# A change to a kernel

A Trainium2 kernel in raw Bass. Each change is traced through the code before it is run; then its result is given, and at the end why.

## The kernel

This version passes the check below. Parts that the changes do not touch are left out, as marked.

~~~python
from contextlib import ExitStack
import numpy as np
import concourse.bass as bass
from concourse import mybir
ALU = mybir.AluOpType
ACT = mybir.ActivationFunctionType
AX = mybir.AxisListType
F32 = mybir.dt.float32
F16 = mybir.dt.float16
F32R = mybir.dt.float32r
BF16 = mybir.dt.bfloat16
U8 = mybir.dt.uint8
# ... lines 13 to 15 left out
B, S, D = 2, 512, 512
NT = B * S // P
KD = D // P
QT = S // P
# ... lines 20 to 22 left out
DQK = 128
KVH = 4
REP = H // KVH
DV = D // H
# ... lines 27 to 33 left out
XS = 2.0 ** 5
WS = 2.0 ** 8
PS_ = 2.0 ** 10
# ... lines 37 to 39 left out
def need(engine, sem, value):
    if isinstance(value, int) and value <= 0:
        return
    engine.wait_ge(sem, value)
# ... lines 44 to 52 left out
class Core:
    def __init__(self, nc, ctx, inputs, out):
# ... lines 55 to 60 left out
        self.ident = self.sb(ctx, "ident", [P, P], F32)
# ... lines 62 to 67 left out
        self.values = (nc.dram_tensor("values_hi", [B, CT * P, H * (DV + 1)], F16, kind="Internal").ap(),
                       nc.dram_tensor("values_lo", [B, CT * P, D], F16, kind="Internal").ap())
        self.rows = nc.dram_tensor("rows", [B * S, D], F32, kind="Internal").ap()
# ... lines 71 to 101 left out
class Norm:
    LATE = 3
    def __init__(self, c, ctx, ready, banks, to=None, norm=True, X=None, store=False):
# ... lines 105 to 159 left out
    def low(self, dve, t):
        part = (slice(None), slice(None), slice(t * P, (t + 1) * P))
        dve.wait_ge(self.xt_hi, t + 1)
        self.c.nc.vector.scalar_tensor_tensor(out=self.XTl[part], in0=self.bank(t).rearrange("p (k q) -> p k q", k=KD),
                                              scalar=self.scale, in1=plain(self.XTh[part]), op0=ALU.mult,
                                              op1=ALU.subtract).then_inc(self.xt_lo, 1)
# ... lines 166 to 192 left out
class GateInput:
# ... lines 194 to 201 left out
    def load(self, sp):
        sp.dma_start(self.w32[:], self.wg.rearrange("(k p) n -> p k n", p=P)).then_inc(self.arrived, 16)
        sp.dma_start(self.bb[:], self.bias.partition_broadcast(P)).then_inc(self.arrived, 16)
    def split(self, dve):
# ... lines 206 to 208 left out
        self.c.nc.vector.tensor_tensor(self.wl[:], self.w32[:], plain(self.wh[:]), ALU.subtract).then_inc(self.parts, 1)
class Gate:
# ... lines 211 to 214 left out
        self.XTh, self.XTl, _ = c.wide
# ... lines 216 to 233 left out
        of = self.inputs[r]
# ... lines 235 to 256 left out
    def choose(self, dve, r):
# ... lines 258 to 274 left out
        v.tensor_tensor(E[:], G[:], over_e(m), ALU.subtract).then_inc(self.shifted, 1)
# ... lines 276 to 286 left out
class RouterInput:
# ... lines 288 to 294 left out
        self.before32, self.before, self.ones = sb("before32", [P, P + NT + 1]), sb("before", [P, P], BF16), sb("ones", [P, P], BF16)
        self.arrived = ctx.enter_context(c.nc.semaphore("route_arrived"))
        self.parts = ctx.enter_context(c.nc.semaphore("route_parts"))
    def load(self, sp):
        c = self.c
        sp.dma_start(self.w32[:], self.wg.rearrange("(k p) n -> p k n", p=P)).then_inc(self.arrived, 16)
        sp.dma_start(self.bb[:], self.bias.partition_broadcast(P)).then_inc(self.arrived, 16)
        sp.dma_start(self.sel_b[:], self.selection.partition_broadcast(P)).then_inc(self.arrived, 16)
        sp.dma_start(self.below[:], c.inp["c_below"].partition_broadcast(P)).then_inc(self.arrived, 16)
        sp.dma_start(self.small[:], c.inp["c_small"].partition_broadcast(P)).then_inc(self.arrived, 16)
        sp.dma_start(self.before32[:], c.inp["c_before"]).then_inc(self.arrived, 16)
    def split(self, dve):
# ... lines 307 to 310 left out
        nc.vector.scalar_tensor_tensor(out=self.wl[:], in0=self.w32[:], scalar=WS, in1=self.wh[:],
                                       op0=ALU.mult, op1=ALU.subtract).then_inc(self.parts, 1)
        nc.vector.tensor_copy(self.before[:], self.before32[:, 0:P]).then_inc(self.parts, 1)
        nc.vector.memset(self.ones[:], 1.0).then_inc(self.parts, 1)
class Router:
# ... lines 316 to 323 left out
        self.c, self.of = c, of
        self.wh, self.wl, self.bb, self.sel_b, self.below = of.wh, of.wl, of.bb, of.sel_b, of.below
        self.small, self.before, self.ones = of.small, of.before, of.ones
# ... lines 327 to 334 left out
        self.slot, self.order = sb("slot", [P, NT, n]), sb("order", [P, NT, n])
# ... lines 336 to 353 left out
        self.tokens, self.to = sb("tokens", [P, TILES], U32), sb("to", [P, TILES], U32)
# ... lines 355 to 359 left out
        self.ring, self.due = sb("ring", [1, TILES], I32), sb("due", [1, TILES], I32)
# ... lines 361 to 429 left out
    def select(self, dve):
# ... lines 431 to 433 left out
        over = lambda a: a[:].unsqueeze(2).broadcast_to([P, NT, n])
# ... lines 435 to 441 left out
        v.tensor_tensor(E[:], G[:], over(m), ALU.subtract).then_inc(self.shifted, 1)
# ... lines 443 to 529 left out
    def weigh(self, dve):
        v, n, E, m = self.c.nc.vector, self.Q, self.E, self.m
        link = lambda i: self.link(dve, i)
        over = lambda a: a[:].unsqueeze(2).broadcast_to([P, NT, n])
# ... lines 534 to 547 left out
        v.tensor_tensor(low, self.share[:], high, ALU.subtract).then_inc(self.weighed, 1)
# ... lines 549 to 552 left out
class SharedFront:
# ... lines 554 to 563 left out
    def load(self, sp, i, stack):
        sp.dma_start(self.staged(stack).rearrange("p (k n) -> p k n", k=KD),
                     self.dram[i][NE - 1].rearrange("(k p) n -> p k n", p=P)).then_inc(self.arrived[i], 16)
# ... lines 567 to 571 left out
    def split_lo(self, dve, i, stack):
        dve.wait_ge(self.hi, i + 1)
        self.c.nc.vector.scalar_tensor_tensor(out=self.part(2 * i + 1), in0=self.staged(stack), scalar=WS, in1=self.part(2 * i),
                                              op0=ALU.mult, op1=ALU.subtract).then_inc(self.ready, 1)
def phase_ffn1(c, W, gate, shared, **end):
# ... lines 577 to 580 left out
    with ExitStack() as ctx:
# ... lines 582 to 619 left out
        def _(sp):
            for w in w_in:
                sp.sem_inc(w, 16)
            for n in range(2, LOADS):
                if n == 3:
                    sp.dma_start(c.rows.rearrange("(t p) d -> p t d", p=P), c.X[:]).then_inc(rows_stored, 16)
# ... lines 626 to 830 left out
        def _(dve):
            def split_lo(n):
# ... lines 833 to 835 left out
                nc.vector.scalar_tensor_tensor(out=flat(WB[:, slot, 2 * i + 1]), in0=flat(st[:, n % 2]), scalar=WS,
                                               in1=flat(WB[:, slot, 2 * i]), op0=ALU.mult, op1=ALU.subtract).then_inc(w_ready, 1)
# ... lines 838 to 843 left out
            def shared_low(b, m):
                dve.wait_ge(gh_done, before_shared(b * KD + m) + 1)
                nc.vector.tensor_tensor(Gl[:, m, :], g32[:], Gh[:, m, :], ALU.subtract).then_inc(gl_done, 1)
            def x_low(j):
                dve.wait_ge(x_hi, j + 1)
                nc.vector.scalar_tensor_tensor(out=tl[:, j % 2], in0=c.PS[:, XTU, :].rearrange("p (k q) -> p k q", k=KD),
                                               scalar=XS, in1=th[:, j % 2], op0=ALU.mult, op1=ALU.subtract).then_inc(x_lo, 1)
            def g_low(j):
                part = (slice(None), slice(None), slice((j % 2) * P, (j % 2 + 1) * P))
                dve.wait_ge(gh_done, KD + j + 1)
                nc.vector.tensor_tensor(Gl[part], c.PS[:, TG, :].rearrange("p (k q) -> p k q", k=KD), Gh[part],
                                        ALU.subtract).then_inc(gl_done, 1)
# ... lines 856 to 905 left out
class ExpertWeights:
# ... lines 907 to 927 left out
    def load(self, sp, n, e):
        for i in range(3):
            need(sp, self.w_lo, self.CH * (n - 1) + self.LAST[i])
            src = (self.dram[i][e].rearrange("(k p) n -> p k n", p=P) if isinstance(e, int) else
                   self.dram[i][bass.ds(e, 1)].rearrange("e (k p) n -> p (e k) n", p=P))
            sp.dma_start(self.stage[i][:], src).then_inc(self.w_in[i], 16)
# ... lines 934 to 940 left out
    def split_lo(self, pool, n, q):
        for ch in range(self.CH):
            pool.wait_ge(self.w_hi, self.CH * n + ch + 1)
            self.c.nc.gpsimd.tensor_tensor(self.piece(self.low[q], ch), self.piece(self.stage, ch),
                                           plain(self.piece(self.high[q], ch)), ALU.subtract).then_inc(self.w_lo, 1)
def phase_ffn0(c, W, weights, gates, Y, front, **end):
    nc = c.nc
    XTh, XTl, _ = c.wide
# ... lines 949 to 952 left out
    N = ROUNDS * NE
    BR = 72
    with ExitStack() as ctx:
# ... lines 956 to 1018 left out
        def _(pool):
            def body(n, q, more):
                for m in (0, 2):
                    pool.wait_ge(g_hi, UP * n + m + 1)
                    nc.gpsimd.tensor_tensor(at(Gl, m), g32[:, m, :], plain(at(Gh, m)), ALU.subtract).then_inc(g_lo, 1)
# ... lines 1024 to 1044 left out
        def _(pe):
# ... lines 1046 to 1051 left out
            def up(n, q, ms):
                pe.wait_ge(w_lo, CH * n + LAST[0])
                for m in ms:
                    b, mt = divmod(m, M0)
# ... lines 1056 to 1062 left out
            def second(n, q):
                pe.wait_ge(w_lo, CH * n + LAST[1])
                for m in range(UP):
                    b, mt = divmod(m, M0)
# ... lines 1067 to 1219 left out
        def _(dve):
            def split_bias():
# ... lines 1222 to 1224 left out
                nc.vector.tensor_tensor(bd[64:BR], bd32[64:BR], plain(bd[64:BR]), ALU.subtract).then_inc(bd_lo, 1)
            def h_part(n, m):
                dve.wait_ge(h_hi, UP * n + m + 1)
                nc.vector.tensor_tensor(at(Hl, m), h32[:, m, :], plain(at(Hh, m)), ALU.subtract).then_inc(h_lo, 1)
            def turned_w(r):
                dve.wait_ge(wt_hi, 2 * (r + 1))
                nc.vector.tensor_tensor(WT[32:32 + NE].rearrange("e t p -> e (t p)"),
                                        c.PS[0:NE, 4:6, :].rearrange("e a b -> e (a b)"),
                                        plain(WT[0:NE]).rearrange("e t p -> e (t p)"), ALU.subtract).then_inc(wt_lo, 1)
            def g_parts(n):
                for m in range(UP):
# ... lines 1236 to 1240 left out
                    if m % 2 == 1:
                        dve.wait_ge(g_hi, k + 1)
                        nc.vector.tensor_tensor(at(Gl, m), g32[:, m, :], plain(at(Gh, m)),
                                                ALU.subtract).then_inc(g_lo_dve, 1)
# ... lines 1245 to 1309 left out
class Attn1Front:
    GH = 4
# ... lines 1312 to 1328 left out
    def load(self, sp, g, i):
        for h in range(self.GH):
            cols = slice(h * DQK, (h + 1) * DQK)
            head = self.dram[i][self.GH * g + h] if isinstance(g, int) else self.dram[i][bass.ds(self.GH * g + h, 1)]
            if i < 3:
                pat = "(k p) e -> p k e" if isinstance(g, int) else "o (k p) e -> p (o k) e"
                sp.dma_start(self.stage[i][:, :, cols], head.rearrange(pat, p=P)).then_inc(self.w_in[i], 16)
            else:
                pat = "e d -> e d" if isinstance(g, int) else "o e d -> e (o d)"
                sp.dma_start(self.stage[i][:, h, :], head.rearrange(pat)).then_inc(self.w_in[i], 16)
# ... lines 1339 to 1342 left out
    def weight_hi(self, dve, g, i):
        dve.wait_ge(self.w_in[i], 16 * self.GH * (g + 1))
        self.c.nc.vector.tensor_scalar(self.high[i][:], self.stage[i][:], WS, None, ALU.mult).then_inc(self.w_hi, 1)
    def weight_hi_act(self, act, i):
        act.wait_ge(self.w_in[i], 16 * self.GH)
        act.wait_ge(self.w_hi, i)
        self.c.nc.scalar.activation(self.high[i][:], self.stage[i][:], ACT.Copy, scale=WS).then_inc(self.w_hi, 1)
    def weight_lo(self, dve, g, i):
        dve.wait_ge(self.w_hi, 4 * g + i + 1)
        flat = lambda a: a[:].rearrange("p k n -> p (k n)")
        self.c.nc.vector.scalar_tensor_tensor(out=flat(self.low[i]), in0=flat(self.stage[i]), scalar=WS, in1=flat(self.high[i]),
                                              op0=ALU.mult, op1=ALU.subtract).then_inc(self.w_lo, 1)
# ... lines 1355 to 1363 left out
    def v_low(self, dve, g, t, bank):
        dve.wait_ge(self.v_hi, NT * g + t + 1)
        self.c.nc.vector.scalar_tensor_tensor(out=self.Vl[:, t, :], in0=self.c.PS[:, bank, :], scalar=1.0 / WS,
                                              in1=self.Vh[:, t, :], op0=ALU.mult, op1=ALU.subtract).then_inc(self.v_lo, 1)
class Cross1Front:
    GS = 4
    R = 3 * DV
    MS = 32.0
    def __init__(self, c, ctx):
# ... lines 1373 to 1376 left out
        KS, QS, Vh, Vl, self.tri, self.triT = Region(c, c.nc.sbuf_usable_end // 32 * 32 - size, size).place(names)
        self.KS, self.QS, self.Vh, self.Vl = [KS], [QS], [Vh], [Vl]
        sem = lambda name: ctx.enter_context(c.nc.semaphore(f"cross1_{name}"))
        self.stack_in = [sem(f"stack{g}_in") for g in range(B * H // self.GS)]
        self.values_in = [sem(f"values{b}_in") for b in range(B)]
    def load_keys(self, sp, g):
        b, h4 = divmod(g, H // self.GS)
        for n, part in enumerate((0, 1, 0)):
            src = self.c.ctxT[part][b].rearrange("(k f p) s -> f p k s", f=4, p=DV)[h4]
            sp.dma_start(self.KS[g][n * DV:(n + 1) * DV], src).then_inc(self.stack_in[g], 16)
        sp.dma_start(self.KS[g][self.R:self.R + 2].rearrange("p h s -> p (h s)").bitcast(F32),
                     self.c.inp["c_shift"]).then_inc(self.stack_in[g], 16)
    def load_queries(self, sp, g):
        b, h4 = divmod(g, H // self.GS)
        rows = slice(h4 * DV, (h4 + 1) * DV)
        for n, part in enumerate((self.c.XTh, self.c.XTh, self.c.XTl)):
            sp.dma_start(self.QS[g][n * DV:(n + 1) * DV], part[rows, :, b * S:(b + 1) * S]).then_inc(self.stack_in[g], 16)
    def load_values(self, sp, b):
        for part, to in zip(self.c.values, (self.Vh[b][:].rearrange("p t h e -> p t (h e)"), self.Vl[b][:])):
            sp.dma_start(to, part[b].rearrange("(t p) n -> p t n", p=P)).then_inc(self.values_in[b], 16)
def phase_attn1(c, front, cross, **end):
    nc = c.nc
    GH = 4
    NG = H // GH
    U = GH * B
    EARLY = NT - 2
    SC = 1.0 / float(np.sqrt(DQK)) / (XS * XS)
    FAR = 3.0e38
    with ExitStack() as ctx:
        sb = lambda name, shape, dt: c.sb(ctx, name, shape, dt)
        sem = lambda name: c.sem(ctx, name)
        front.stage.append(sb("stage3", [P, KD, GH * DQK], F32))
        front.high.append(sb("wh3", [P, KD, GH * DQK], F16))
        front.low.append(sb("wl3", [P, KD, GH * DQK], F16))
# ... lines 1411 to 1420 left out
        Zh = sb("Zh", [P, GH, B * S], F16)
        Zl = sb("Zl", [P, GH, B * S], F16)
# ... lines 1423 to 1428 left out
        s_done, max_done = sem("s_done"), sem("max_done")
        exp_done, inv_done, norm_done = sem("exp_done"), sem("inv_done"), sem("norm_done")
        t_done, pt_hi, pt_lo = sem("t_done"), sem("pt_hi"), sem("pt_lo")
        z_done, z_act, z_lo = sem("z_done"), sem("z_act"), sem("z_lo")
# ... lines 1433 to 1436 left out
        def _(sp):
            def load(g):
                for i in range(4):
                    need(sp, w_lo, 4 * (g - 1) + i + 1)
                    front.load(sp, g, i)
            sp.dma_start(bq[:], c.inp["attn1_bT"]).then_inc(bias_in, 16)
            sp.dma_start(causal[:], c.inp["c_causal"]).then_inc(causal_in, 16)
            front.load(sp, 0, 3)
            cross.load_values(sp, 0)
            cross.load_keys(sp, 0)
            with sp.Fori(1, NG) as g:
                load(g)
            sp.wait_ge(norm.xt_lo, QT)
            cross.load_queries(sp, 0)
            norm.store(sp)
        @block.gpsimd
        def _(pool):
            def z_part(g, u, uu):
                hh, b = divmod(uu, B)
                to = slice(b * S, (b + 1) * S)
                pool.wait_ge(z_act, 2 * u + 2)
                nc.gpsimd.tensor_tensor(Zl[:, hh, to], z32[:, uu % 2, :], Zh[:, hh, to], ALU.subtract).then_inc(z_lo, 1)
# ... lines 1459 to 1468 left out
        def _(pe):
            def qk(g, u, uu, j):
                hh, b = divmod(uu, B)
# ... lines 1472 to 1475 left out
                for k in range(KD):
                    w = slice(hh * DQK, (hh + 1) * DQK)
# ... lines 1478 to 1481 left out
            def scores(u, uu, qt):
# ... lines 1483 to 1485 left out
                need(pe, max_done, QT * u + qt - 1)
                w = (qt + 1) * P
                out = c.PS[:, 2 + qt % 2, 0:w]
                tok = slice(qt * P, (qt + 1) * P)
                products(pe, out, (Qh[:, q, 0, tok], Ql[:, q, 0, tok]),
                         (Qh[:, q, 1, 0:w], Ql[:, q, 1, 0:w])).then_inc(s_done, 1)
            def turn(u, half):
                for qt in (2 * half, 2 * half + 1):
                    pe.wait_ge(norm_done, QT * u + qt + 1)
                    need(pe, pt_lo, QT * u + qt - 1)
                    for kt in range(qt + 1):
                        last = pe.transpose(c.PS[:, 4 + qt % 2, kt * P:(kt + 1) * P], Pr[:, qt, kt * P:(kt + 1) * P],
                                            c.ident[:])
                    last.then_inc(t_done, 1)
            def values(u, uu):
                hh, b = divmod(uu, B)
# ... lines 1502 to 1504 left out
                for kt in range(KD):
                    v = slice(hh * DQK, (hh + 1) * DQK)
                    last = products(pe, c.PS[:, 6 + q, kt * P:S], (Vh[:, b * QT + kt, v], Vl[:, b * QT + kt, v]),
                                    (PTh[:, q, kt, kt * P:S], PTl[:, q, kt, kt * P:S]),
                                    start=(kt == 0), stop=(kt == KD - 1))
                last.then_inc(z_done, 1)
# ... lines 1511 to 1517 stand in the diff
                    pe.wait_ge(qk_act, 4 * U * (g + 1))
                else:
# ... lines 1520 to 1525 stand in the diff
                if isinstance(g, int) and g == NG - 1 and t >= 3:
                    if t == 3:
                        pe.wait_ge(max_done, QT * U * NG)
                    norm.pe_step(pe, t - 1)
            def v_tile(g, t):
                if t < 2:
# ... lines 1532 to 1584 left out
        def _(act):
            def head_bias(i, g, hh):
                return bq[:, i, GH * g + hh:GH * g + hh + 1] if isinstance(g, int) else bq[:, i, bass.ds(GH * g + hh, 1)]
# ... lines 1588 to 1597 left out
            def z_out(g, u, uu):
                hh, b = divmod(uu, B)
                act.wait_ge(z_done, u + 1)
                need(act, z_lo, u - 1)
# ... lines 1602 to 1604 left out
                nc.scalar.activation(z32[:, uu % 2, :], c.PS[:, 6 + uu % 2, :], ACT.Identity,
                                     bias=head_bias(2, g, hh), scale=1.0 / PS_).then_inc(z_act, 1)
                nc.scalar.activation(Zh[:, hh, b * S:(b + 1) * S], c.PS[:, 6 + uu % 2, :], ACT.Identity,
                                     bias=head_bias(2, g, hh), scale=1.0 / PS_).then_inc(z_act, 1)
# ... lines 1609 to 1612 left out
            def exp(u, uu, qt):
                i = (uu % 2) * QT + qt
                w = (qt + 1) * P
                act.wait_ge(max_done, QT * u + qt + 1)
                nc.scalar.activation(Pr[:, qt, 0:w], Pr[:, qt, 0:w], ACT.Exp, bias=nbias[:, i:i + 1],
                                     scale=-1.0, accum_out=rsum[:, i:i + 1]).then_inc(exp_done, 1)
            def turned(u, uu, qt):
# ... lines 1620 to 1622 left out
                nc.scalar.activation(PTh[:, uu % 2, 0:qt + 1, qt * P:(qt + 1) * P],
                                     c.PS[:, 4 + qt % 2, 0:(qt + 1) * P].rearrange("p (k q) -> p k q", q=P),
                                     ACT.Copy, scale=PS_).then_inc(pt_hi, 1)
# ... lines 1626 to 1659 left out
        def _(dve):
            def qk_lo_part(u, uu, j):
                q = uu % 2
                dve.wait_ge(qk_act, 4 * u + 2 * j + 2)
                nc.vector.tensor_tensor(Ql[:, q, j, :], q32[:, q, j, :], Qh[:, q, j, :], ALU.subtract).then_inc(qk_lo, 1)
# ... lines 1665 to 1693 left out
            def maximum(u, uu, qt):
# ... lines 1695 to 1700 left out
                nc.vector.tensor_tensor_reduce(out=Pr[:, qt, 0:w], in0=c.PS[:, 2 + qt % 2, 0:w], in1=causal[:, S - w:S],
                                               scale=-SC, scalar=FAR, op0=ALU.add, op1=ALU.min,
                                               accum_out=nbias[:, i:i + 1]).then_inc(max_done, 1)
            def turned(u, uu, qt):
                dve.wait_ge(pt_hi, QT * u + qt + 1)
                part = (slice(None), uu % 2, slice(0, qt + 1), slice(qt * P, (qt + 1) * P))
                nc.vector.scalar_tensor_tensor(
                    out=PTl[part], in0=c.PS[:, 4 + qt % 2, 0:(qt + 1) * P].rearrange("p (k q) -> p k q", q=P),
                    scalar=PS_, in1=PTh[part], op0=ALU.mult, op1=ALU.subtract).then_inc(pt_lo, 1)
# ... lines 1710 to 1755 left out
            nc.vector.tensor_copy(cross.triT[:], front.triT32[:]).then_inc(const_done, 1)
            nc.vector.tensor_copy(cross.tri[:], front.tri32[:]).then_inc(const_done, 1)
# ... lines 1758 to 1762 left out
class Cross0Front:
    PIECES = 4
    W = S2 // PIECES
    def __init__(self, c, ctx):
# ... lines 1767 to 1773 left out
        self.piece_in, self.m_in = [sem(f"piece{q}_in") for q in range(2)], sem("m_in")
        self.ct_hi, self.ct_lo, self.m_done = sem("ct_hi"), sem("ct_lo"), sem("m_done")
    def load(self, sp, i):
        b, n = divmod(i, self.PIECES)
        need(sp, self.ct_lo, KD * (i - 1))
        src = self.c.inp["ctxT"][b][:, n * self.W:(n + 1) * self.W].rearrange("(k p) s -> p k s", p=P)
        sp.dma_start(self.stage[i % 2][:], src).then_inc(self.piece_in[i % 2], 16)
    def load_mask(self, sp):
        sp.dma_start(self.m32[:], self.c.inp["mask"].partition_broadcast(P)).then_inc(self.m_in, 16)
    def part(self, parts, i, k):
        b, n = divmod(i, self.PIECES)
        rows = slice(None) if k is None else slice(k, k + 1)
        return parts[b][:, rows, n * self.W:(n + 1) * self.W], self.stage[i % 2][:, rows, :]
    def split_hi(self, act, i, k=None):
        act.wait_ge(self.piece_in[i % 2], 16 * (i // 2 + 1))
        high, stage = self.part(self.high, i, k)
        self.c.nc.scalar.activation(high, stage, ACT.Copy, scale=XS).then_inc(self.ct_hi, KD if k is None else 1)
    def split_lo(self, dve, i, k=None):
        dve.wait_ge(self.ct_hi, KD * (i + 1) if k is None else KD * i + k + 1)
        high, _ = self.part(self.high, i, k)
        low, stage = self.part(self.low, i, k)
        self.c.nc.vector.scalar_tensor_tensor(out=low, in0=stage, scalar=XS, in1=high, op0=ALU.mult,
                                              op1=ALU.subtract).then_inc(self.ct_lo, KD if k is None else 1)
    def mask_row(self, dve, b):
        dve.wait_ge(self.m_in, 16)
# ... lines 1799 to 1802 left out
def phase_attn0(c, after, **end):
    nc = c.nc
    U = REP * B
    N = KVH * U
    SC = 1.0 / float(np.sqrt(DQK)) / (XS * XS)
# ... lines 1808 to 1842 left out
        b, hh = divmod(tl, REP + 1)
        return g, b, hh
    with ExitStack() as ctx:
# ... lines 1846 to 1873 left out
        s_done, max_done, exp_done = sem("s_done"), sem("max_done"), sem("exp_done")
# ... lines 1875 to 1893 left out
        def _(sp):
            def load(g):
                need(sp, w_lo, (REP + 1) * g)
                sp.dma_start(wk32[:], c.inp["attn0_wk"][g].rearrange("(k p) n -> p k n", p=P)).then_inc(wk_in, 16)
                sp.dma_start(wq32[:], c.inp["attn0_wq"][g].rearrange("(k p) n -> p k n", p=P)).then_inc(wq_in, 16)
# ... lines 1899 to 1910 left out
            sp.dma_start(c.ident[:], c.inp["c_ident"]).then_inc(ident_in, 16)
# ... lines 1912 to 1927 left out
        def _(pool):
# ... lines 1929 to 1936 left out
            def low(n):
# ... lines 1938 to 1941 left out
                nc.gpsimd.tensor_tensor(lo, r32[:, n % 2, :], hi, ALU.subtract).then_inc(r_lo, 1)
# ... lines 1943 to 1952 left out
        def _(pe):
# ... lines 1954 to 1996 left out
            def turn_z(t):
# ... lines 1998 to 2000 left out
                if t == QT:
                    pe.wait_ge(z_out, N)
                    pe.wait_ge(max_done, QT * N)
# ... lines 2004 to 2069 left out
        def _(act):
# ... lines 2071 to 2081 left out
            def exp(u, qt):
                i = (u % 2) * QT + qt
                w = SP0[qt]
                act.wait_ge(max_done, QT * u + qt + 1)
                nc.scalar.activation(Pr[:, u % 2, qt, 0:w], Pr[:, u % 2, qt, 0:w], ACT.Exp, bias=nbias[:, i:i + 1],
                                     scale=-1.0).then_inc(exp_done, 1)
            def turned(u, j):
# ... lines 2089 to 2092 left out
                nc.scalar.activation(PTh[:, u % 2, first:last], c.PS[:, 4 + (NTU * u + j) % 2, 0:last - first],
                                     ACT.Copy, scale=PS_).then_inc(pt_hi, 1)
# ... lines 2095 to 2154 left out
        def _(dve):
# ... lines 2156 to 2161 left out
            def weights_low(g, hh):
                src = wk32[:] if hh == 0 else wq32[:, :, (hh - 1) * DQK:hh * DQK]
                dve.wait_ge(w_hi, (REP + 1) * g + hh + 1)
                nc.vector.scalar_tensor_tensor(out=wl[:, g % 2, hh], in0=src, scalar=WS, in1=wh[:, g % 2, hh],
                                               op0=ALU.mult, op1=ALU.subtract).then_inc(w_lo, 1)
# ... lines 2167 to 2171 left out
            def maximum(u, qt):
# ... lines 2173 to 2176 left out
                nc.vector.tensor_tensor_reduce(out=Pr[:, u % 2, qt, 0:SP0[qt]], in0=score_bank(u, qt)[:, 0:SP0[qt]],
                                               in1=mask[:, part], scale=-SC, scalar=FAR, op0=ALU.add, op1=ALU.min,
                                               accum_out=nbias[:, i:i + 1]).then_inc(max_done, 1)
            def turned(u, j):
                dve.wait_ge(pt_hi, NTU * u + j + 1)
                first, last = turn_columns(j)
                nc.vector.scalar_tensor_tensor(
                    out=PTl[:, u % 2, first:last], in0=c.PS[:, 4 + (NTU * u + j) % 2, 0:last - first], scalar=PS_,
                    in1=PTh[:, u % 2, first:last], op0=ALU.mult, op1=ALU.subtract).then_inc(pt_lo, 1)
# ... lines 2186 to 2197 left out
            def output_weights_low(k):
                dve.wait_ge(wo_hi, k + 1)
                nc.vector.scalar_tensor_tensor(out=wol[:, k, :], in0=wo32[:, k, :], scalar=WS, in1=woh[:, k, :],
                                               op0=ALU.mult, op1=ALU.subtract).then_inc(wo_lo, 1)
# ... lines 2202 to 2204 left out
            def z_part(t):
                part = (slice(None), slice(None), slice(t * P, (t + 1) * P))
                dve.wait_ge(zt_hi, t + 1)
                nc.vector.scalar_tensor_tensor(out=ZTl[part], in0=c.PS[:, z_turn_bank(t), :].rearrange("p (k q) -> p k q", k=KD),
                                               scalar=XS, in1=ZTh[part], op0=ALU.mult, op1=ALU.subtract).then_inc(zt_lo, 1)
            def turned_input(i):
                part = (slice(None), slice(None), slice(i * PIECE, (i + 1) * PIECE))
                dve.wait_ge(x_hi, i + 1)
                nc.vector.scalar_tensor_tensor(out=c.XTl[part], in0=xT[part], scalar=XS, in1=c.XTh[part],
                                               op0=ALU.mult, op1=ALU.subtract).then_inc(x_parts, 1)
            def value_part(t):
                dve.wait_ge(v_hi, t + 1)
                nc.vector.scalar_tensor_tensor(out=Vl[:, t, :, 0:DV],
                                               in0=c.PS[:, 4 + t % 4, 0:KVH * DV].rearrange("p (g e) -> p g e", g=KVH),
                                               scalar=1.0 / WS, in1=Vh[:, t, :, 0:DV], op0=ALU.mult,
                                               op1=ALU.subtract).then_inc(v_lo, 1)
# ... lines 2221 to 2232 left out
            nc.vector.scalar_tensor_tensor(out=wvl[:], in0=wv32[:], scalar=WS, in1=wvh[:],
                                           op0=ALU.mult, op1=ALU.subtract).then_inc(wv_lo, 1)
# ... lines 2235 to 2253 left out
            nc.vector.tensor_copy(c.identb[:], c.ident[:]).then_inc(ident_done, 1)
# ... lines 2255 to 2300 left out
def phase_cross0(c, weights, front, **end):
    nc = c.nc
    SC = 1.0 / float(np.sqrt(D)) / (XS * XS)
    NC = B * CT
    with ExitStack() as ctx:
# ... lines 2306 to 2324 left out
        s_done, max_done, bias_done = sem("s_done"), sem("max_done"), sem("bias_done")
# ... lines 2326 to 2336 left out
        def _(sp):
            tiles = c.inp["ctx"].rearrange("b (t p) d -> p (b t) d", p=P)
            def load(i):
                sp.dma_start(C32[:, 2 * i:2 * i + 2, :], tiles[:, 2 * i:2 * i + 2, :]).then_inc(c_in[i], 16)
# ... lines 2341 to 2376 left out
        def _(pe):
            def scores(t):
# ... lines 2379 to 2382 left out
                for half in range(2):
                    bank = c.PS[:, 2 * (t % 2) + half, :]
                    keys = slice(half * 512, half * 512 + 512)
# ... lines 2386 to 2390 left out
            def turn(t):
                pe.wait_ge(exp_done, t + 1)
                need(pe, pt_lo, t)
                for k in range(CT):
                    last = pe.transpose(c.PS[:, 4 + k // 4, (k % 4) * P:(k % 4 + 1) * P], Pr[:, t % 2, k * P:(k + 1) * P],
                                        c.ident[:])
# ... lines 2397 to 2419 left out
        def _(act):
# ... lines 2421 to 2426 left out
            for t in range(NT):
# ... lines 2428 to 2430 left out
                nc.scalar.activation(Pr[:, q, :], c.PS[:, 2 * q:2 * q + 2, :].rearrange("p a b -> p (a b)"), ACT.Exp,
                                     bias=nbias[:, q:q + 1], scale=SC, accum_out=rsum[:, q:q + 1]).then_inc(exp_done, 1)
# ... lines 2433 to 2436 left out
                nc.scalar.activation(PTh[:, q, :], c.PS[:, 4:6, :].rearrange("p a b -> p (a b)"), ACT.Copy,
                                     scale=PS_).then_inc(pt_hi, 1)
# ... lines 2439 to 2451 left out
        def _(dve):
            def context_low(t):
                dve.wait_ge(c_hi, t + 1)
                nc.vector.scalar_tensor_tensor(out=Cl[:, t, :], in0=C32[:, t, :], scalar=XS, in1=Ch[:, t, :],
                                               op0=ALU.mult, op1=ALU.subtract).then_inc(c_lo, 1)
            def maximum(t):
                q = t % 2
                dve.wait_ge(s_done, t + 1)
                nc.vector.tensor_reduce(nmax[:, q:q + 1], c.PS[:, 2 * q:2 * q + 2, :], AX.XY, ALU.max,
                                        negate=True).then_inc(max_done, 1)
                dve.wait_ge(max_done, t + 1)
                nc.vector.tensor_scalar(nbias[:, q:q + 1], nmax[:, q:q + 1], SC, None, ALU.mult).then_inc(bias_done, 1)
# ... lines 2464 to 2470 left out
            for t in range(NT):
# ... lines 2472 to 2479 left out
                nc.vector.scalar_tensor_tensor(out=PTl[:, q, :], in0=c.PS[:, 4:6, :].rearrange("p a b -> p (a b)"),
                                               scalar=PS_, in1=PTh[:, q, :], op0=ALU.mult, op1=ALU.subtract).then_inc(pt_lo, 1)
# ... lines 2482 to 2484 left out
                if t == 0:
                    nc.vector.tensor_reduce(valid[:], m8, AX.X, ALU.max).then_inc(v_done, 1)
                    dve.wait_ge(v_done, 1)
                    nc.vector.tensor_scalar(valid[:], valid[:], 1.0 / (PS_ * XS), None, ALU.mult).then_inc(v_done, 1)
# ... lines 2489 to 2505 left out
            for t in range(NT):
                norm.low(dve, t)
def phase_cross1(c, cross, shared, **end):
    nc = c.nc
    SC = 1.0 / float(np.sqrt(DV)) / (XS * XS)
    OFF = S2 - S
    K0 = OFF // P
# ... lines 2513 to 2518 stand in the diff
    ON_POOL = (0, 2, 4, 6, 7)
    with ExitStack() as ctx:
        sb = lambda name, shape, dt: c.sb(ctx, name, shape, dt)
        sem = lambda name: c.sem(ctx, name)
        for g in range(1, N // GS):
            cross.KS.append(sb(f"KS{g}", [P, GS, S2], F16))
            cross.QS.append(sb(f"QS{g}", [P, GS, S], F16))
        for b in range(1, B):
            cross.Vh.append(sb(f"Vh{b}", [P, CT, H, DV + 1], F16))
            cross.Vl.append(sb(f"Vl{b}", [P, CT, D], F16))
        KS, QS, Vh, Vl, tri, triT = cross.KS, cross.QS, cross.Vh, cross.Vl, cross.tri, cross.triT
        P32 = sb("P32", [P, SLOTS, S], F32)
        M = sb("M", [P, N // GS, GS, QT], F32)
        mt = sb("mt", [GS * QT, P], F32)
        mh, ml = sb("mh", [GS * QT, P], F16), sb("ml", [GS * QT, P], F16)
# ... lines 2534 to 2536 left out
        s_done, max_done = sem("s_done"), sem("max_done")
        m_turned, m_shift, m_hi, m_lo, m_in = sem("m_turned"), sem("m_shift"), sem("m_hi"), sem("m_lo"), sem("m_in")
# ... lines 2539 to 2544 left out
        def head(n):
            b, i = divmod(n, H)
            return b, i // GS + 4 * (i % GS), n // GS, i % GS
        def wait_lo(engine, n, kt):
            on_pool = kt in ON_POOL
            mine = [k for k in range(CT) if (k in ON_POOL) == on_pool]
            engine.wait_ge(lo_pool if on_pool else lo_dve, len(mine) * n + mine.index(kt) + 1)
        def first_query(kt):
            return max(kt - K0, 0) * P
        def z_bank(n):
# ... lines 2555 to 2563 stand in the diff
            ops.tensor_tensor(PTl[:, (CT * n + kt) % RING, cols], P32[:, (CT * n + kt) % SLOTS, cols], PTh[:, (CT * n + kt) % RING, cols],
# ... lines 2565 to 2585 stand in the diff
                    shared.load(sp, i, KS[1 + i])
            norm.store(sp)
        @block.gpsimd
        def _(pool):
            def add(n):
                b, h, _, _ = head(n)
                pool.wait_ge(z_out, n + 1)
# ... lines 2593 to 2601 left out
        def _(pe):
            def max_tile(n, qt):
                _, _, g, h = head(n)
                i = QT * n + qt
                if qt == 0 and h == 0:
                    pe.wait_ge(cross.stack_in[g], 16 * 7)
                need(pe, max_done, i - 1)
                w = OFF + (qt + 1) * P
                lhs = QS[g][0:R, h, qt * P:(qt + 1) * P]
                pe.matmul(c.PS[:, 2 * (i % 2), :], lhs, KS[g][0:R, h, 0:512], start=True, stop=True)
                pe.matmul(c.PS[:, 2 * (i % 2) + 1, 0:w - 512], lhs, KS[g][0:R, h, 512:w], start=True, stop=False,
# ... lines 2613 to 2627 stand in the diff
                last = pe.matmul(bank[:, q0:S], KS[g][0:R + 2, h, kt * P:(kt + 1) * P], QS[g][0:R + 2, h, q0:S],
                                 start=True, stop=(kt < K0), skip_group_check=True)
                if kt >= K0:
                    last = pe.matmul(bank[:, q0:q0 + P], c.identb[:], triT[:], start=False, stop=True,
                                     skip_group_check=True)
                last.then_inc(e_done, 1)
            def value_tile(n, kt):
                b, h, _, _ = head(n)
                wait_lo(pe, n, kt)
                if kt == 0:
# ... lines 2638 to 2644 stand in the diff
                    pe.matmul(z_bank(n)[:, qt, :], PTh[:, slot, q], hi, start=(kt == 0 and qt == 0), stop=False,
                              skip_group_check=True)
                    pe.matmul(z_bank(n)[:, qt, 0:DV], PTh[:, slot, q], lo, start=False, stop=False,
                              skip_group_check=True)
# ... lines 2649 to 2669 stand in the diff
        @block.scalar
        def _(act):
            for n in range(N):
                for kt in range(CT):
                    i = CT * n + kt
                    cols = slice(first_query(kt), S)
                    act.wait_ge(e_done, i + 1)
                    if i >= SLOTS:
                        wait_lo(act, *divmod(i - SLOTS, CT))
                    need(act, z_done, i + 1 - RING)
                    nc.scalar.activation(P32[:, i % SLOTS, cols], c.PS[:, 4 + i % 2, cols], ACT.Exp, scale=SC)
                    nc.scalar.activation(PTh[:, i % RING, cols], c.PS[:, 4 + i % 2, cols], ACT.Exp,
                                         scale=SC).then_inc(exp_done, 1)
# ... lines 2683 to 2689 left out
                    norm.high(act, t)
        @block.vector
        def _(dve):
            def max_tile(n, qt):
                i = QT * n + qt
                w = OFF + (qt + 1) * P
                dve.wait_ge(s_done, i + 1)
# ... lines 2697 to 2711 stand in the diff
                nc.vector.reciprocal(rinv[:, n % 2].unsqueeze(2), z_bank(n)[:, :, DV:ZW]).then_inc(inv_done, 1)
# ... lines 2713 to 2722 stand in the diff
                    i, lo = divmod(n - (N - 5), 2)
                    if n == N - 5:
                        dve.wait_ge(z_done, CT * H)
                    (shared.split_lo if lo else shared.split_hi)(dve, i, KS[1 + i])
# ... lines 2727 to 2738 stand in the diff
                    for t in range(QT):
                        norm.factors(dve, t)
            for t in range(QT):
                norm.low(dve, t)
            for t in range(QT, NT):
                norm.moments(dve, t)
                if t > QT:
# ... lines 2746 to 2749 left out
def mixture_and_attention(c, W, context, cross):
    with ExitStack() as ctx:
# ... lines 2752 to 2754 left out
        phase_cross0(c, weights, context, to=c.wide)
# ... lines 2756 to 2759 left out
        phase_attn1(c, front, cross)
def decoder(nc, inputs, out, phases):
    ctx = ExitStack()
    with ctx:
# ... lines 2764 to 2768 left out
        context, cross = Cross0Front(c, ctx), Cross1Front(c, ctx)
        for p in phases:
            p(c, W, context, cross)
PHASES = [
    lambda c, W, context, cross: phase_attn0(c, context),
    mixture_and_attention,
    lambda c, W, context, cross: phase_cross1(c, cross, c.shared),
    lambda c, W, context, cross: phase_ffn1(c, W, c.route, c.shared, store=True),
]
def constants():
# ... lines 2779 to 2784 left out
    out = {
# ... lines 2786 to 2792 left out
        "c_shift": np.full((2, Cross1Front.GS * S2), -Cross1Front.MS, np.float16).view(np.float32),
# ... lines 2794 to 2833 left out
def kernel(**inputs):
# ... lines 2835 to 2838 left out
    dram = {
        k: nc.dram_tensor(f"in_{k}", a.shape, mybir.dt.from_np(a.dtype), kind="ExternalInput").ap()
# ... lines 2841 to 2846 left out
~~~

## The check

Each version is built for the chip and then run in the instruction-level simulator with its race detector on. The run must end, and the outputs must be finite and agree with the reference within bounds. A version can fail by a data race, a semaphore race, a deadlock, NaN or inf, wrong values, a read of memory that it has not written, or a refusal by the build. The simulator fills memory that was never written with NaN and refuses most reads of bytes that still belong to an earlier tile.

## Change 1, to the kernel above

~~~diff
--- before.py
+++ after.py
@@ -1511,7 +1511,7 @@
             def output(g, t):
                 if t == 0:
                     pe.wait_ge(w_lo, 4 * g + 4)
-                    pe.wait_ge(z_lo, U * g + U - 1)
+                    pe.wait_ge(z_lo, U * g + U - 3)
                 if t == QT:
                     pe.wait_ge(z_lo, U * (g + 1))
                 if t < 2:
@@ -1520,6 +1520,8 @@
                     pe.wait_ge(added, NT * g + t - 1)
                 tok = slice(t * P, (t + 1) * P)
                 for hh in range(GH):
+                    if t == 0 and hh == GH - 1:
+                        pe.wait_ge(z_lo, U * g + U - 1)
                     last = products(pe, c.PS[:, t % 2, :], (Zh[:, hh, tok], Zl[:, hh, tok]),
                                     (wh[3][:, hh, :], wl[3][:, hh, :]), start=(hh == 0), stop=(hh == GH - 1))
                 last.then_inc(o_done, 1)
@@ -2513,6 +2515,9 @@
     GS, R, MS = cross.GS, cross.R, cross.MS
     N = B * H
     LEAD = GS + 2
+    FIRST = GS // 2
+    UNITS = [(0, 0, FIRST), (0, FIRST, GS)] + [(g, 0, GS) for g in range(1, N // GS)]
+    RAMP = ((0, 1, 2, 3, 4, 5, 6, 7), (0, 1, 3, 4, 5, 7), (0, 1, 3, 5, 7), (1, 3, 4, 5, 7))
     SLOTS = 6
     RING = CT + 5
     ZW = DV + 1
@@ -2555,9 +2560,23 @@
             return c.PS[:, 6 + n % 2, 0:QT * ZW].rearrange("p (q e) -> p q e", q=QT)
         def turned_bank(n):
             return c.PS[0:GS * QT, 6 + n % 2, QT * ZW:QT * ZW + P]
-        def turn_group(n):
+        def turned_in(n):
+            if n == 0:
+                return 1
             m = n + LEAD - 1
-            return m // GS if m % GS == GS - 1 and GS <= m < N else None
+            return m // GS + 1 if m % GS == GS - 1 and GS <= m < N else None
+        def turned_through(n):
+            return 1 + sum(turned_in(i) is not None for i in range(n + 1))
+        def maxima_through(u):
+            g, _, last = UNITS[u]
+            return QT * (GS * g + last)
+        def next_maximum(n, kt):
+            if n < len(RAMP):
+                if kt not in RAMP[n]:
+                    return None
+                m = QT * GS + sum(len(places) for places in RAMP[:n]) + RAMP[n].index(kt)
+                return divmod(m, QT)
+            return (n + LEAD, kt // 2) if kt % 2 == 1 and n + LEAD < N else None
         def low_part(engine, ops, n, kt, done):
             cols = slice(first_query(kt), S)
             engine.wait_ge(exp_done, CT * n + kt + 1)
@@ -2565,21 +2584,28 @@
                                  ALU.subtract).then_inc(done, 1)
         @block.sync
         def _(sp):
-            def shift_rows(g):
-                sp.wait_ge(m_lo, g + 1)
-                sp.dma_start(QS[g][R:R + 1], mh[:]).then_inc(m_in, 16)
-                sp.dma_start(QS[g][R + 1:R + 2], ml[:]).then_inc(m_in, 16)
+            def shift_rows(u):
+                g, j, k = UNITS[u]
+                sp.wait_ge(m_lo, u + 1)
+                sp.dma_start(QS[g][R:R + 1, j:k], mh[0:(k - j) * QT]).then_inc(m_in, 16)
+                sp.dma_start(QS[g][R + 1:R + 2, j:k], ml[0:(k - j) * QT]).then_inc(m_in, 16)
             half = N // GS // B
-            for g in range(1, half):
-                cross.load_queries(sp, g)
-                cross.load_keys(sp, g)
+            def load(groups):
+                for g in groups:
+                    cross.load_queries(sp, g)
+                    cross.load_keys(sp, g)
+            load(range(1, 2))
             shift_rows(0)
-            for g in range(half, N // GS):
-                cross.load_queries(sp, g)
-                cross.load_keys(sp, g)
+            load(range(2, half))
+            shift_rows(1)
+            shift_rows(2)
+            load(range(half, half + 2))
+            shift_rows(3)
+            load(range(half + 2, N // GS))
             cross.load_values(sp, 1)
-            for g in range(1, N // GS):
-                shift_rows(g)
+            for u in range(4, len(UNITS)):
+                g = UNITS[u][0]
+                shift_rows(u)
                 if g >= N // GS - 2:
                     sp.wait_ge(exp_done, CT * H)
                     i = g - (N // GS - 2)
@@ -2613,15 +2639,17 @@
                           skip_group_check=True)
                 pe.matmul(c.PS[:, 2 * (i % 2) + 1, w - 512 - P:w - 512], c.identb[:], tri[:], start=False, stop=True,
                           skip_group_check=True).then_inc(s_done, 1)
-            def turn_maxima(g, n):
-                pe.wait_ge(max_done, QT * GS * (g + 1))
+            def turn_maxima(u, n):
+                g, j, k = UNITS[u]
+                pe.wait_ge(max_done, maxima_through(u))
+                need(pe, m_shift, u)
                 need(pe, z_out, n - 1)
-                pe.transpose(turned_bank(n), M[:, g].rearrange("p j q -> p (j q)"), c.ident[:]).then_inc(m_turned, 1)
+                pe.transpose(turned_bank(n)[0:(k - j) * QT], M[:, g, j:k].rearrange("p j q -> p (j q)"), c.ident[:]).then_inc(m_turned, 1)
             def exp_tile(n, kt):
                 _, _, g, h = head(n)
                 i = CT * n + kt
-                if kt == 0 and n % GS == 0:
-                    pe.wait_ge(m_in, 32 * (n // GS + 1))
+                if kt == 0 and (g, h) in [unit[0:2] for unit in UNITS]:
+                    pe.wait_ge(m_in, 32 * ([unit[0:2] for unit in UNITS].index((g, h)) + 1))
                 need(pe, exp_done, i - 1)
                 q0 = first_query(kt)
                 bank = c.PS[:, 4 + i % 2, :]
@@ -2638,7 +2666,7 @@
                     if n % H == 0:
                         pe.wait_ge(cross.values_in[b], 32)
                     need(pe, z_out, n - 1)
-                    pe.wait_ge(m_shift, 1 + sum(turn_group(i) is not None for i in range(n + 1)))
+                    pe.wait_ge(m_shift, turned_through(n))
                 hi, lo, slot = Vh[b][:, kt, h, :], Vl[b][:, kt, h * DV:(h + 1) * DV], (CT * n + kt) % RING
                 for qt in range(max(kt - K0, 0), QT):
                     q = slice(qt * P, (qt + 1) * P)
@@ -2649,21 +2677,21 @@
                     last = pe.matmul(z_bank(n)[:, qt, :], PTl[:, slot, q], hi, start=False,
                                      stop=(kt == qt + K0), skip_group_check=True)
                 last.then_inc(z_done, 1)
-            for n in range(LEAD):
+            for n in range(GS):
                 for qt in range(QT):
                     max_tile(n, qt)
-                if n == GS:
+                if n == FIRST:
                     turn_maxima(0, 0)
             for n in range(N + 1):
                 for kt in range(CT):
                     if n < N:
                         exp_tile(n, kt)
-                    if kt % 2 == 1 and n + LEAD < N:
-                        max_tile(n + LEAD, kt // 2)
+                    if next_maximum(n, kt) is not None:
+                        max_tile(*next_maximum(n, kt))
                     if n >= 1:
                         value_tile(n - 1, kt)
-                    if kt == 5 and turn_group(n) is not None:
-                        turn_maxima(turn_group(n), n)
+                    if kt == 5 and turned_in(n) is not None:
+                        turn_maxima(turned_in(n), n)
             if not norm.to_dram:
                 for t in range(NT):
                     norm.turn(pe, t)
@@ -2697,15 +2725,17 @@
                 nc.vector.tensor_reduce(M[:, n // GS, n % GS, qt:qt + 1],
                                         c.PS[:, 2 * (i % 2):2 * (i % 2) + 2, :].rearrange("p a b -> p (a b)")[:, 0:w],
                                         AX.X, ALU.max).then_inc(max_done, 1)
-            def shift_parts(g, n):
-                dve.wait_ge(m_turned, g + 1)
-                nc.vector.tensor_scalar(mt[:], turned_bank(n), 1.0 / MS, -float(np.log(PS_)) / SC / MS,
+            def shift_parts(u, n):
+                _, j, k = UNITS[u]
+                rows = slice(0, (k - j) * QT)
+                dve.wait_ge(m_turned, u + 1)
+                nc.vector.tensor_scalar(mt[rows], turned_bank(n)[rows], 1.0 / MS, -float(np.log(PS_)) / SC / MS,
                                         ALU.mult, ALU.add).then_inc(m_shift, 1)
-                dve.wait_ge(m_shift, g + 1)
-                need(dve, m_in, 32 * g)
-                nc.vector.tensor_copy(mh[:], mt[:]).then_inc(m_hi, 1)
-                dve.wait_ge(m_hi, g + 1)
-                nc.vector.tensor_tensor(ml[:], mt[:], mh[:], ALU.subtract).then_inc(m_lo, 1)
+                dve.wait_ge(m_shift, u + 1)
+                need(dve, m_in, 32 * u)
+                nc.vector.tensor_copy(mh[rows], mt[rows]).then_inc(m_hi, 1)
+                dve.wait_ge(m_hi, u + 1)
+                nc.vector.tensor_tensor(ml[rows], mt[rows], mh[rows], ALU.subtract).then_inc(m_lo, 1)
             def output(n):
                 dve.wait_ge(z_done, CT * (n + 1))
                 need(dve, added, n - 1)
@@ -2713,10 +2743,10 @@
                 dve.wait_ge(inv_done, n + 1)
                 nc.vector.tensor_tensor(z[:, n % 2], z_bank(n)[:, :, 0:DV], rinv[:, n % 2].unsqueeze(2).broadcast_to([P, QT, DV]),
                                         ALU.mult).then_inc(z_out, 1)
-            for n in range(LEAD):
+            for n in range(GS):
                 for qt in range(QT):
                     max_tile(n, qt)
-                if n == GS:
+                if n == FIRST:
                     shift_parts(0, 0)
             for n in range(N + 2):
                 if N - 5 <= n < N - 1:
@@ -2727,12 +2757,12 @@
                 for kt in range(CT):
                     if n < N and kt not in ON_POOL:
                         low_part(dve, nc.vector, n, kt, lo_dve)
-                    if kt % 2 == 1 and n + LEAD < N:
-                        max_tile(n + LEAD, kt // 2)
+                    if next_maximum(n, kt) is not None:
+                        max_tile(*next_maximum(n, kt))
                     if kt == 2 and n >= 2:
                         output(n - 2)
-                    if kt == 6 and turn_group(n) is not None:
-                        shift_parts(turn_group(n), n)
+                    if kt == 6 and turned_in(n) is not None:
+                        shift_parts(turned_in(n), n)
                 if H + 4 <= n < H + 4 + QT:
                     norm.moments(dve, n - H - 4)
                 if n == N:
~~~

### Trace

1. The hunks in order.
 - attn1 `output`: the t=0 wait on `z_lo` drops from U*g+U-1 to U*g+U-3, and the old value returns before hh=GH-1. It touches Zh, Zl and PSUM bank 0.
 - cross1 constants: FIRST, UNITS, RAMP.
 - Helpers: `turned_in`, `turned_through`, `maxima_through`, `next_maximum`.
 - SP: `shift_rows` works per unit on part of QS, mh and ml; the loads are reordered.
 - PE: `turn_maxima` by unit with an added `m_shift` wait; `exp_tile` waits on `m_in` by unit; `value_tile` waits on `turned_through`; new prologue and loop.
 - DVE: `shift_parts` on row slices of mt, mh, ml and the turned bank; the same new schedule.

2. attn1: which Z does t=0 need? U=GH*B=8, and `hh, b = divmod(uu, B)`. Tokens 0..127 lie in b=0, so hh=0..3 need uu=0,2,4,6. The wait 8g+5 means uu 0..4 are complete, which covers hh=0,1,2. Before hh=3 the wait is 8g+7, which covers uu=6. `z_part` waits `z_act` 2u+2, so both Zh and z32 precede each z_lo. Writes for uu=5..7 fall on other (hh, b) slices. Bank 0 keeps its `qk_act` wait at t<2. No PE instruction is placed between the products, so the later wait asks for nothing beyond the old one. At t=QT the full wait 8(g+1) remains. This hunk closes.

3. Shapes: `GS*QT` columns, R=3*DV and R+2 rows fit DV=32, H=16, hence N=32 and 8 groups. CT=8, K0=4, QT=4, LEAD=6. UNITS are (0,0,2), (0,2,4), (1,0,4)..(7,0,4), nine in all.

4. Does RAMP hand over without a gap? The prologue gives maxima 0..15. RAMP lengths are 8, 6, 5, 5, a total of 24, so n=0..3 give maxima 16..39, heads 4..9. At n=4, kt=1,3,5,7 give head 10, maxima 40..43. The last is n=25, head 31, and n=26 gives None. Index i=QT*n+qt runs 0..127 without a gap, so `need(pe, max_done, i - 1)`, s_done i+1 and banks 2*(i%2) stay consistent. PE and DVE call one function in the same order.

5. Unit schedule: turned_in(0)=1; n=2 gives m=7, unit 2; n=6 unit 3; then 10, 14, 18, 22, and n=26 gives m=31, unit 8. Every unit 1..8 appears once. Are the maxima issued before PE blocks on them? Unit 0 wants 8 after three heads (12 issued). Unit 1 wants 16, all from the prologue. Unit 2 wants 32 at n=2, kt=5: 30 after n=1, plus kt=0,1,3,5, makes 34, and the needed ones, 30 and 31, are at kt=0 and 1. Unit 3 wants 48 at n=6: 40 after n=3 plus heads 10 and 11 makes 48. Unit 8 wants 128 at n=26; the last maxima are at n=25. On DVE these lie before the wait for the turn.

6. exp_tile waits: n=0 wants m_in 32. Heads (0,2) give index 1, so n=2 wants 64, supplied by the turn at n=0. n=4 wants 96 from n=2, and n=8 wants 128 from n=6. n=28 wants 288 from n=26. Can later DMAs fill an earlier count? `need(dve, m_in, 32 * u)` precedes unit u's mh and its m_lo, and SP issues unit u only after m_lo u+1. Only one pair of DMAs is therefore in flight, and each threshold is that pair's full 32. The Trainium skill's DMA page warns of two DMAs filling one count. Here both DMAs of a pair must contribute all 16 to reach it.

7. SP order as a deadlock question. Group 1 loads precede the first wait; maximum 16 of head 4 needs them at n=0. Groups 2 and 3 follow m_lo 1, which needs only prologue work and is needed at n=2 for head 8. Groups 4 and 5 follow m_lo 3 (n=2) and are wanted at n=10. Groups 6 and 7 follow m_lo 4 (n=6) and are wanted at n=18. Values 1 are wanted at head 16. stack_in still receives 3+1+3=7 DMAs of 16. Units 4..8 have g=3..7, and g>=6 at units 7 and 8 gives i=0,1 as before. No cycle appears.

8. PE and DVE interlock in the ramp. At n=0, kt, PE wants the reduction of tile idx-2, done two kt steps earlier on DVE. Before it, DVE has `low_part` for a kt whose exp PE has already issued. ACT wants the low part of i-6 and z_done i-12. Value tile i-8 is issued in the step of exp i, so tile i-13 is already behind. At n=0, kt=5 PE turns unit 1, wanting m_shift 1 from the prologue. DVE at kt=6 wants m_turned 2 and m_in 32. Its kt=5 low part and maximum have their producers issued before that turn. It closes.

9. PSUM bank 6 is turned twice for n=0. Unit 0's transpose is read by `tensor_scalar`, and m_shift 1 then releases PE's unit 1 through `need(pe, m_shift, u)`. value_tile(0,0) waits turned_through(0)=2, so its start=True comes after unit 1 has been read. At n=2 the turn wants z_out 1, and output(0) sits at DVE n=2, kt=2, before kt=6; bank 6 is then idle because value_tile(1) uses bank 7. value_tile(2) wants 3. At n=26 turned_through gives 9, matching nine units. The Trainium skill's PSUM page makes a clear cover a bank by quadrant; no accumulation group is open in bank 6 at any turn.

10. Partial slices. The transpose takes M[:, 0, 0:2] as [128, 8] to [8, 128] at partition 0. mt, mh and ml use rows 0:8, so no row is read unwritten. The DMA moves 8*128=1024 elements to QS[0][96, 0:2], 2*512=1024 contiguous; row j*4+qt lands at head j, column qt*128. Unit 1 goes to 2:4 from rows 0:8, also in order. Does writing QS rows 96,97 for heads 2,3 meet a PE read? `exp_tile` for heads 0,1 reads other columns, and `max_tile` reads partitions 0..95 only. DVE writes to M heads 2,3 are other columns than unit 0's transpose input.

11. mt, mh and ml reuse: DVE overwrites mt in unit 1 after unit 0's ml instruction. This is a write after a read, and the wait for m_turned 2 covers it: unit 1's transpose waits for max_done 16, and DVE issues maxima 12 to 15 after unit 0's ml instruction. Each read after write keeps its wait: m_shift u+1, then m_hi u+1.

12. Weighing. The riskiest new access is unit 1's second transpose into bank 6 with QS[0] filled in two parts. It is closed by `need(pe, m_shift, u)`, `turned_through(n)` and the unit-indexed m_in wait. Counts, banks and producers agree at the first, middle and last trips. The forecast is that it passes.

Verdict before the run: it passes the check (chance of passing: 90 in 100).

### Result

The version passed the check. It also gave the right result on a Trainium2 chip.

## Why change 1 passed

A near version failed with a data race:

~~~text
RaceCondition: Single-core race (core 0)
WRITE(KS2_357) without proper synchronization with prior op WRITE(KS2_357) that updates shared_w1_in to 16, but this WRITE only waited on shared_w1_in >= 0. Both are SDMA packets (numbered per (queue, engine) ring, over the whole run, in the order their producers registered them): prior is packets on HWDGE queue of SP (qSPDynamicHW) engines 0,1,2,3,4,5,6,7,8,9,10,11,12,13,14,15 (#247 on engine 0); current is packets on HWDGE queue of SP (qSPDynamicHW) engines 0,1,2,3,4,5,6,7,8,9,10,11,12,13,14,15 (#250 on engine 0): same ring (engine 0), but no packet from #247 up to (not including) #250 carri [cut]
[cut]
~~~

From that version to this one:

~~~diff
--- before.py
+++ after.py
@@ -2605,4 +2605,5 @@
             cross.load_values(sp, 1)
             for u in range(4, len(UNITS)):
+                g = UNITS[u][0]
                 shift_rows(u)
                 if g >= N // GS - 2:
~~~

The loop over units 4 to 8 reuses two key buffers. Under `if g >= N // GS - 2` it computes `i = g - (N // GS - 2)` and runs `shared.load(sp, i, KS[1 + i])`. With N // GS = 8, `g = UNITS[u][0]` gives g = 3, 4, 5, 6, 7. Only the last two pass the test, so KS[1] and KS[2] are each loaded once. They are loaded after `sp.wait_ge(exp_done, CT * H)`, which covers heads 0 to 15 and so the last exp reads of groups 1 and 2.

The near version lacks that line. In `_(sp)` itself nothing then binds `g`, because the names in `shift_rows` and `load` are local to them. The closure finds the value left by `for g in range(1, N // GS)` around `cross.KS.append`, which is 7. Every unit then passes the test with i = 1, so KS[2] would be written five times and KS[1] never. The message names exactly that: WRITE(KS2_357) against WRITE(KS2_357), the prior one raising shared_w1_in to 16, with no wait on it between them.

The rule is the Trainium skill's "DMA: Bandwidth & Descriptors": DMAs on one queue are not ordered in their writes, only a completion semaphore orders them. The missing KS[1] load was not reached. The near version on a chip: not run.

The trace in hindsight. The forecast was right. Step 7 decided it: "Units 4..8 have g=3..7, and g>=6 at units 7 and 8 gives i=0,1", which is what the printed lines give. It did not name `g = UNITS[u][0]` as the guard, nor note that an outer `g` of 7 would stand in for it, and it did not tie `exp_done` 128 to the reads of KS[1] and KS[2]. The pass agrees with its open ordering claims in steps 6, 8 and 9. The shapes in step 3, H=16 and so N=32, rest on left-out lines, though the printed patterns fit them.

To carry over. When a loop over groups becomes a loop over units, check that every old loop variable still used in the body is bound in that scope. A closure may supply the last value of an outer loop and aim repeated DMAs at one buffer.
